# A change to a kernel

A Trainium2 kernel in Tile for eight cores. Each change is traced through the code before it is run; then its result is given, and at the end why.

## The inputs

From the reference program:

~~~python
kernel_name = 'mk_seq_postln_d1_jaxref_r4_feab58'
~~~

The reference program's inputs, by name, type and shape, before any split over the cores:

~~~text
L0_attn_x: bfloat16 [4, 2048, 256]
L0_attn_Wq: bfloat16 [256, 256]
L0_attn_bq: bfloat16 [256]
L0_attn_Wk: bfloat16 [256, 256]
L0_attn_bk: bfloat16 [256]
L0_attn_Wv: bfloat16 [256, 256]
L0_attn_bv: bfloat16 [256]
L0_attn_Wo: bfloat16 [256, 256]
L0_attn_bo: bfloat16 [256]
L0_ffn_w_gate: bfloat16 [704, 256]
L0_ffn_w_up: bfloat16 [704, 256]
L0_ffn_w_down: bfloat16 [256, 704]
~~~

## The kernel

This version passes the check below. Parts that the changes do not touch are left out, as marked.

~~~python
import numpy as np
import concourse.bass as bass
import concourse.tile as tile
from concourse import mybir
from concourse.libnrt import PhysicalAddress, get_dma_mask_from_physical, logical_to_physical_core_id
BF = mybir.dt.bfloat16
F32 = mybir.dt.float32
I16 = mybir.dt.int16
I32 = mybir.dt.int32
ALU = mybir.AluOpType
ACTF = mybir.ActivationFunctionType
# ... lines 12 to 18 stand in the diff
    x = ins["L0_attn_x"][:, :, :].rearrange("b n d -> (b n) d")
    out = outs[0][:, :, :].rearrange("b n d -> (b n) d")
# ... lines 21 to 33 stand in the diff
    def emit_all(slots):
        free = {k: [0.0] * v for k, v in slots.items()}
        eng, todo = {}, list(ops)
        while todo:
            best, cand = None, []
            for o in todo:
                if any(p["end"] is None for p in o["deps"]):
# ... lines 41 to 59 stand in the diff
        tc.sbuf_pool(name="work", bufs=4) as wp,
        tc.psum_pool(name="ps_s", bufs=2) as pss,
        tc.psum_pool(name="ps_o", bufs=1) as pso,
        tc.psum_pool(name="ps_t", bufs=1) as pst_,
# ... lines 64 to 118 stand in the diff
        mem = {}
        def psum(key, pool, shape, dt, tag):
# ... lines 121 to 127 stand in the diff
            for e in range(2):
                V.tensor_scalar(bqm[:, e, :], bf[:, 0, :], mk[:, e:e + 1], None, op0=ALU.mult)
        o_b = op(DV, 0.6, bias_copy, [o_bt], rel=("t",), pr=-3)
# ... lines 131 to 135 left out
        qgT = cp.tile([128, 2, 2, 64], BF, name="qgT")
        sqk = cp.tile([128, 2, 1152], BF, name="sqk")
        sqq = cp.tile([128, 2, 1024], BF, name="sqq")
# ... lines 139 to 145 stand in the diff
        def transposes(key, tiles, c):
            ps = psum(key, psy, [128, 128 * len(tiles)], BF, "y")
            for i, t in enumerate(tiles):
                T.transpose(ps[:, 128 * i:128 * i + 128], xt[:, t, 128 * c:128 * c + 128], ident[:])
        o_xT, o_k, o_q, o_v = {}, {}, {}, {}
        def x_to_T(i, tiles, n0, at):
            n = 128 * len(tiles)
            done = []
            for c in range(2):
                tr = op(PE, 0.11 * len(tiles), lambda c=c: transposes(("x", n0, c), tiles, c), acq=("y",), at=at, pr=-2)
                if c == 0:
                    done.append(op(DV, 0.07 + n / 1900, lambda c=c: V.tensor_copy(xT[:, c, n0:n0 + n], mem["x", n0, c][:]),
                                   [tr], rel=("y",), pr=-4))
                else:
                    done.append(op(AC, 0.1 + n / 1200, lambda c=c: S.activation(xT[:, c, n0:n0 + n], mem["x", n0, c][:], ACTF.Copy),
                                   [tr], rel=("y",), pr=-4))
            o_xT[i] = done
        def project_k(i, n0, n, pr):
            o_k[i] = []
            for c in range(2):
                m = op(PE, n / 600, lambda c=c: mm_proj(("k", n0, c), "k", xT, c, n0, n), o_xT[i], acq=("g",), pr=pr)
                if c == 0:
                    o = op(DV, 0.2 + n / 960, lambda c=c: V.tensor_scalar(
                        kT[:, c, n0:n0 + n], mem["k", n0, c][:, 0:n], bf[:, 1, c:c + 1], None, op0=ALU.add),
                        [m, o_b], rel=("g",), pr=pr)
                else:
                    o = op(AC, 0.15 + n / 1200, lambda c=c: S.activation(
                        kT[:, c, n0:n0 + n], mem["k", n0, c][:, 0:n], ACTF.Identity, bias=bf[:, 1, c:c + 1]),
                        [m, o_b], rel=("g",), pr=pr)
                o_k[i].append(o)
                sqs.append(op(PL, 0.1 + n * 0.0019, lambda c=c: G.tensor_tensor(
                    sqk[:, c, n0:n0 + n], kT[:, c, n0:n0 + n], kT[:, c, n0:n0 + n], op=ALU.mult), [o], pr=30))
# ... lines 178 to 199 stand in the diff
                                 rhs=w4["v"][:, k, :], start=k == 0, stop=k == 1, skip_group_check=True)
            def ev():
                pv = mem["v", t0][:].rearrange("p (t h d) -> p t h d", t=n, d=16)
                if t0 < 8:
                    S.activation(vx[:, t0:t1, :, 0:16], pv, ACTF.Copy)
# ... lines 205 to 212 stand in the diff
        def halo_mask():
            V.tensor_copy(hm[0:64, :], par[0:64, 0:1])
            V.tensor_copy(hm[64:128, :], par[64:128, 1:2])
        o_ones = op(PL, 2.1, lambda: G.memset(vx[:], 1.0), pr=-9)
        o_ws0 = op(PL, 0.6, lambda: G.memset(ws[:], 0.0), pr=-8)
        ws = cp.tile([128, 608], BF, name="ws")
        am = cp.tile([128, 44], F32, name="wam")
        sc = cp.tile([128, 44], F32, name="wsc")
# ... lines 221 to 227 left out
        def amax_w():
            V.tensor_reduce(out=am[:], in_=w3(wraw[:]), op=ALU.max, axis=AX.X, apply_absolute_value=True)
        def scale_w():
# ... lines 231 to 239 stand in the diff
        def floor_w():
            V.tensor_scalar(wm_[:].bitcast(I32), wv_[:].bitcast(I32), 0x7F800000, None, op0=ALU.bitwise_and)
            V.tensor_scalar(wm_[:], wm_[:], 1.0, 1.5 * 2.0 ** 22, op0=ALU.max, op1=ALU.mult)
        o = op(DV, 1.1, floor_w, [oa, ob], pr=-6)
        def round_w(E, c):
            E.tensor_tensor(wv_[:, c], wv_[:, c], wm_[:, c], op=ALU.add)
            E.tensor_tensor(wv_[:, c], wv_[:, c], wm_[:, c], op=ALU.subtract)
        def gate_up_w(m):
            V.tensor_tensor(wqz[0:96, 256 * m:256 * m + 256].rearrange("p (j b) -> p b j", j=16),
                            wv_[0:96, 256 * m:256 * m + 256].rearrange("p (b j) -> p b j", j=16),
                            bcw(sc[0:96, 16 * m:16 * m + 16], 96, 16), op=ALU.mult)
        def down_w(E, b0, b1):
            E.tensor_tensor(wqz[96:128, :].rearrange("p (j b) -> p b j", j=16)[:, b0:b1, :],
# ... lines 253 to 261 stand in the diff
                for k in range(2):
                    T.transpose(ps[:, 2 * m + k, :], wqz[0:88, 256 * m + 128 * k:256 * m + 128 * k + 128], ident[0:88, 0:88])
        def tr_d():
            ps = psum("wd", psy, [88, 8, 32], BF, "y")
            for c in range(8):
                T.transpose(ps[:, c, :], wqz[96:128, 88 * c:88 * c + 88], ident[96:128, 96:128])
        o = op(PE, 0.4, tr_gu, [oa], acq=("y",), pr=-6)
        oa = op(DV, 0.3, lambda: V.tensor_copy(ws[:, 0:352].rearrange("p (m n) -> p m n", m=4), mem["wt"][:]), [o, o_ws0],
                rel=("y",), pr=-6)
        o = op(PE, 0.5, tr_d, [oa2, ob], acq=("y",), pr=-6)
        ob = op(DV, 0.25, lambda: V.tensor_copy(ws[0:88, 352:608].rearrange("p (c n) -> p c n", c=8), mem["wd"][:]),
                [o, o_ws0], rel=("y",), pr=-6)
        def gather_w():
            with tc.collective(replica_groups=GROUP, shared_outs=[wall[:]], sems=1) as cc:
                inc = cc.remote_dma_broadcast_einops(wall[:], ws[:], remote_sem=cc.sems[0], repeat="R p f -> S p R f")
# ... lines 277 to 284 stand in the diff
        values(2, 4, -0.5, 0)
        project_k(1, 512, 512, 0.5)
        project_q(1, 512, 512, 1.5, xT, qT, sqq, o_xT[1])
        values(4, 6, 1.5, 1)
        values(6, 8, 2.5, 1)
        x_to_T(2, (8,), 1024, 7.0)
        project_k(2, 1024, 128, 3.5)
        values(8, 9, 3.5, 2)
        def tr_xg():
            ps = psum("xg", pst_, [128, 2, 64], BF, "t")
# ... lines 295 to 297 left out
        o = op(DV, 0.2, lambda: V.tensor_copy(xgT[:], mem["xg"][:]), [o], rel=("t",), pr=1)
        project_q("g", 0, 64, 2, xgT, qgT, sqg, [o])
        bop = cp.tile([1, 256], BF, name="bop")
        def mm_bop():
            ps = psum("bop", psy, [1, 256], F32, "y")
            for k in range(2):
                T.matmul(ps[:], lhsT=bqk[:, 2, k:k + 1], rhs=w4["o"][:, k, :], start=k == 0, stop=k == 1)
        o = op(PE, 0.5, mm_bop, [o_b], acq=("y",), pr=0, at=6.0)
        o_bop = op(DV, 0.35, lambda: V.tensor_add(bop[:], mem["bop"][:], bor[:]), [o], rel=("y",), pr=0)
        recv = cp.tile([128, 8, 8, 256], BF, name="recv")
        yo = cp.tile([128, 8, 256], BF, name="yo")
        x2s, xqs = {}, {}
        jb = lambda a: a.rearrange("p (j b) -> p j b", j=16)
# ... lines 311 to 327 stand in the diff
            def amax():
# ... lines 329 to 335 stand in the diff
                    V.reciprocal(small(K("ib"), nb, BF)[:], mem[K("sb")][:])
            def scaled():
                V.tensor_tensor(jb(small(K("v"), n, BF)[:]), jb(src()),
                                mem[K("ib")][:].unsqueeze(1).to_broadcast([128, 16, nb]), op=ALU.mult)
            def expo():
                V.tensor_scalar(small(K("m"), n, BF)[:].bitcast(I16), mem[K("v")][:].bitcast(I16), 0x7F80, None,
                                op0=ALU.bitwise_and)
# ... lines 343 to 345 left out
            def add(a, sub):
# ... lines 347 to 358 left out
            for i in range(halves):
# ... lines 360 to 362 left out
                done.append(op(PL, 0.1 + n / halves * 0.002, lambda i=i: dequant(16 * i // halves, 16 * (i + 1) // halves), [p], pr=pr))
# ... lines 364 to 366 left out
        oga = cp.tile([64, 8, 276], F32, name="oga")
        o17 = lambda a: a[:, 0:272].rearrange("p (h d) -> p h d", d=17)
        all_k = lambda: [o for i in range(2) for o in o_k[i]]
# ... lines 370 to 376 stand in the diff
                    T.matmul(pp[:, t], lhsT=kT[r, c, 128 * tt:128 * tt + 128], rhs=qgT[r, c, :, :],
                             start=True, stop=True, skip_group_check=True)
            def expo(c, g, th):
                pe = mem["pe", c, g, th] = wp.tile([128, 4, 2, 64], BF, name="pge", tag="pge", bufs=6)
                S.activation(pe[:], mem["gs", c, g, th][:], ACTF.Exp, scale=0.25)
            def pv(c, g):
                h0 = 8 * c + 2 * g
                og = psum(("og", c, g), pst_, [64, 2, 17], F32, "t")
                for e in range(2):
                    for t in range(8):
                        T.matmul(og[:, e, :], lhsT=mem["pe", c, g, t // 4][:, t % 4, e, :], rhs=vx[:, t, h0 + e, :],
                                 start=e == 0 and t == 0, stop=t == 7, skip_group_check=True)
            for c in range(2):
# ... lines 390 to 397 stand in the diff
            return done
        def bound(pr):
            srcs = []
            for c in range(2):
                for h in range(2):
                    srcs.append((2 * c + h, sqq[:, c, 512 * h:512 * h + 512]))
                    srcs.append((4 + 2 * c + h, sqk[:, c, 512 * h:512 * h + 512]))
            for c in range(2):
                srcs.append((8 + c, sqk[:, c, 1024:1152]))
                srcs.append((10 + c, sqg[:, c, :]))
            def mm():
                ps = psum("nrm", psy, [96, 512], F32, "y")
                for n, (i, a) in enumerate(srcs):
                    T.matmul(ps[:, 0:a.shape[-1]], lhsT=wind[:, 96 - 8 * i:192 - 8 * i], rhs=a, start=n == 0,
                             stop=n == len(srcs) - 1, skip_group_check=True)
            nr = cp.tile([96, 1], BF, name="nr")
            row = cp.tile([1, 12, 8], F32, name="row")
            red = cp.tile([1, 4, 16], F32, name="red")
            def to_row():
                T.matmul(psum("row", psy, [1, 96], F32, "y")[:], lhsT=nr[:], rhs=ident[0:96, 0:96], start=True, stop=True)
            def combine():
                r2 = lambda i: row[:, i:i + 4, :].rearrange("p (c h) d -> p c h d", h=2)
                f = lambda i: red[:, i, :].rearrange("p (c d) -> p c d", c=2)
                V.tensor_tensor(f(0), r2(0)[:, :, 0, :], r2(0)[:, :, 1, :], op=ALU.max)
                V.tensor_tensor(f(1), r2(4)[:, :, 0, :], r2(4)[:, :, 1, :], op=ALU.max)
# ... lines 423 to 429 stand in the diff
            o = op(DV, 1.0, combine, [o], pr=pr)
            o0 = op(PL, 0.1, lambda: G.memset(ogs[:, 272:276], 0.0), pr=pr)
            return op(DV, 0.1, lambda: V.tensor_reduce(out=ogs[0:1, 272:273], in_=red[:, 2, :], op=ALU.max, axis=AX.X), [o, o0], pr=pr)
        def gather_global():
            with tc.collective(replica_groups=GROUP, shared_outs=[oga[:]], sems=1) as cc:
                inc = cc.remote_dma_broadcast_einops(oga[:], ogs[:], remote_sem=cc.sems[0], repeat="R p f -> S p R f")
                cc.wait_inc(cc.sems[0], inc, acquire=[oga[:]])
            nc.sync.dma_start(out=ogr[:], in_=oga[:, bass.ds((pid // 2) * 2 + (pid + 1) % 2, 1), :].rearrange("p a f -> p (a f)"))
        def attention(j, pr, o_glob=None):
# ... lines 439 to 441 left out
            kdeps = [o for i in {qs // 512, (qs + 128) // 512, pk // 512} for o in o_k[i]]
            qdeps = o_q[qs // 512]
# ... lines 444 to 450 stand in the diff
                mm(pp[:, :, 0:128], slice(qs, qs + 128), slice(qs, qs + 128))
# ... lines 452 to 458 stand in the diff
                if c == 0:
                    mem["o", j] = pso.tile([128, 16, 17], F32, name="o_ps", tag="o")
                o_ps, pt = M("o"), M("pt")
                for h in range(8 * c, 8 * c + 8):
                    T.matmul(o_ps[:, h, :], lhsT=pt[:, h, 0:128], rhs=vx[:, j, h, :], start=h == 0, stop=False,
                             skip_group_check=True)
                for h in range(8 * c, 8 * c + 8):
                    T.matmul(o_ps[64:128, h, :], lhsT=pt[0:64, h, 128:192], rhs=vx[0:64, j + 1, h, :], start=False,
                             stop=True, skip_group_check=True)
                    T.matmul(o_ps[0:64, h, :], lhsT=pt[64:128, h, 128:192], rhs=vx[64:128, tp, h, :], start=False,
                             stop=True, skip_group_check=True)
            last, first = None, True
# ... lines 471 to 492 stand in the diff
                on = mem["on", j] = wp.tile([128, 256], BF, name="on", tag="on")
                V.tensor_tensor(on[:].rearrange("p (h d) -> p h d", d=16), src()[:, :, 0:16],
                                mem["rc", j][:].unsqueeze(2).to_broadcast([128, 16, 16]), op=ALU.mult)
            def tr():
                ps = psum(("tr", j), pst_, [128, 2, 128], BF, "t")
                for c in range(2):
# ... lines 499 to 505 stand in the diff
                T.matmul(y[:], lhsT=ident[:], rhs=xt[:, j, :], start=False, stop=False)
                for c in range(2):
# ... lines 508 to 515 stand in the diff
                return xqs[j][:]
# ... lines 517 to 572 stand in the diff
                o = op(PE, 0.4, lambda hf=hf: trh(hf), [qs_[hf]], acq=("t",), pr=pr)
                cps.append(op(AC, 0.5, lambda hf=hf: cph(hf), [o], rel=("t",), pr=pr))
# ... lines 575 to 581 stand in the diff
                             rhs=wall[0:88, :, 352 + 32 * c:384 + 32 * c], start=False, stop=c == 7)
            o = op(PE, 0.8, lambda: z_(0), [cps[0]], acq=("y",), pr=pr)
# ... lines 584 to 591 stand in the diff
        def hand_over(cc, sends, takes):
            for i in sends:
                t0, t1 = bounds[i]
                nc.sync.dma_start(out=ov[0][:, t0:t1, :], in_=yo[:, t0:t1, :])
            for arm in tc.SwitchCoreId([mybir.EngineType.Pool, mybir.EngineType.SP], n=256):
# ... lines 597 to 599 left out
                if rank:
                    mask = get_dma_mask_from_physical(int(arm) % 128, phys)
                    for i in sends:
                        t0, t1 = bounds[i]
                        cc.remote_dma(recv[:, rank, t0:t1, :], yo[:, t0:t1, :], remote_sem=cc.sems[i],
                                      pid=pa.pnc, routing_id=pa.rid, dma_engine_mask=mask)
                else:
                    if 0 in sends:
                        cc.wait_entry_barrier(synchronizes=[])
                    for i in takes:
                        t0, t1 = bounds[i]
# ... lines 611 to 614 left out
                        cc.wait_inc(cc.sems[i], cnt, acquire=[recv[:, :, t0:t1, :]])
                        for r in range(1, 8):
                            nc.sync.dma_start(out=ov[r][:, t0:t1, :], in_=recv[:, r, t0:t1, :])
# ... lines 618 to 620 left out
            opened["cc"] = opened["cm"].__enter__()
            hand_over(opened["cc"], (0,), ())
# ... lines 623 to 638 stand in the diff
            emit_all({"s": 2, "o": 1, "t": 1, "g": 2, "y": 2, "att": 4, "ffn": 4, "pge": 6})
~~~

## The check

Each version is built for the chip and then run in the instruction-level simulator with its race detector on. The run must end, and the outputs must be finite and agree with the reference within bounds. A version can fail by a data race, a semaphore race, a deadlock, NaN or inf, wrong values, a read of memory that it has not written, or a refusal by the build. The simulator fills memory that was never written with NaN and refuses most reads of bytes that still belong to an earlier tile. Tile gives a tile its slot at its first write; tiles of one tag take their slots in the order in which the code first writes them, while other ready work may be reordered; a deadlock over slots is found when the kernel is built.

## Change 1, to the kernel above

~~~diff
--- before.py
+++ after.py
@@ -12,7 +12,8 @@
 AX = mybir.AxisListType
 GROUP = [list(range(8))]
 def input_shard_spec():
-    return {}
+    rows = (("core_a", "core_b", "hbm"), None)
+    return {"L0_ffn_w_gate": rows, "L0_ffn_w_up": rows, "L0_ffn_w_down": rows}
 def kernel(tc, ins, outs):
     nc = tc.nc
     V, S, G, T = nc.vector, nc.scalar, nc.gpsimd, nc.tensor
@@ -21,13 +22,12 @@
     Wq, Wk, Wv, Wo = (ins["L0_attn_W" + c] for c in "qkvo")
     bq, bk, bv, bo = (ins["L0_attn_b" + c] for c in "qkvo")
     wg, wu, wd = ins["L0_ffn_w_gate"], ins["L0_ffn_w_up"], ins["L0_ffn_w_down"]
-    pid = nc.sync.partition_id()
-    pia = nc.scalar.partition_id()
     par_np = [[float(1 - r % 2), float(r % 2)] for r in range(8)]
     ET = mybir.EngineType
     ops = []
-    def op(e, d, fn, deps=(), acq=(), rel=(), pr=0.0, lat=0.2, at=0.0):
-        o = dict(e=e, d=d, fn=fn, deps=[p for p in deps if p is not None], acq=acq, rel=rel, pr=pr, lat=lat, at=at,
+    def op(e, d, fn, deps=(), acq=(), rel=(), pr=0.0, lat=0.2, at=0.0, opt=False):
+        d = d * 0.6 if e == "PE" else d
+        o = dict(e=e, d=d, fn=fn, deps=[p for p in deps if p is not None], acq=acq, rel=rel, pr=pr, lat=lat, at=at, opt=opt,
                  n=len(ops), end=None)
         ops.append(o)
         return o
@@ -41,19 +41,24 @@
                     continue
                 if any(len(free[a]) < o["acq"].count(a) for a in o["acq"]):
                     continue
-                t = max([eng.get(o["e"], 0.0), o["at"]] + [p["end"] + p["lat"] for p in o["deps"]]
+                t = max([eng.get(o["e"], 0.0), o["at"]] + [p["end"] + (p["lat"] if p["e"] != o["e"] else (0.14 if o["e"] == "DVE" else 0.0)) for p in o["deps"]]
                         + [sorted(free[a])[o["acq"].count(a) - 1] for a in o["acq"]])
                 cand.append((t, o))
             t0 = min(c[0] for c in cand)
-            t, o = min((c for c in cand if c[0] <= t0 + 0.3), key=lambda c: (c[1]["pr"], c[1]["n"]))
+            t, o = min((c for c in cand if c[0] <= t0 + WIN), key=lambda c: (c[1]["pr"], c[1]["n"]))
+            todo.remove(o)
+            if o["opt"] and t > o["at"] + 1.0:
+                o["end"] = t
+                continue
             o["end"] = t + o["d"]
             eng[o["e"]] = o["end"]
             for a in o["acq"]:
                 free[a].remove(min(free[a]))
             for a in o["rel"]:
                 free[a].append(o["end"] + 0.1)
-            todo.remove(o)
             o["fn"]()
+    WIN = 0.05
+    EARLY = 2
     PE, AC, DV, PL = "PE", "ACT", "DVE", "POOL"
     with (
         tc.sbuf_pool(name="const", bufs=1) as cp,
@@ -64,55 +69,55 @@
         tc.psum_pool(name="ps_g", bufs=2) as psg,
         tc.psum_pool(name="ps_y", bufs=2) as psy,
     ):
+        w4 = {nm: cp.tile([128, 2, 256], BF, name="w" + nm) for nm in "kqvo"}
+        wsrc = {"k": Wk, "q": Wq, "v": Wv, "o": Wo}
+        load_w = lambda eng, nm: eng.dma_start(out=w4[nm][:], in_=wsrc[nm][:, :].rearrange("(c p) n -> p c n", p=128))
         xt = cp.tile([128, 9, 256], BF, name="xt")
+        wraw = cp.tile([128, 704], BF, name="wraw")
+        V.memset(wraw[64:96, 0:512], 1.0)
+        V.memset(wraw[0:96, 512:704], 1.0)
+        pid = nc.sync.partition_id()
         nc.sync.dma_start(out=xt[:, 0:4, :], in_=x[bass.ds(pid * 1024, 512), :].rearrange("(t p) d -> p t d", p=128))
+        load_w(S, "k")
+        pia = nc.scalar.partition_id()
         S.dma_start(out=xt[:, 4:8, :], in_=x[bass.ds(pia * 1024 + 512, 512), :].rearrange("(t p) d -> p t d", p=128))
+        load_w(S, "q")
         ident = cp.tile([128, 128], BF, name="ident")
         wind = cp.tile([128, 192], BF, name="wind")
-        wraw = cp.tile([128, 704], BF, name="wraw")
         ones1 = cp.tile([1, 128], BF, name="ones1")
         neghalf = cp.tile([128, 1], F32, name="neghalf")
         mk = cp.tile([128, 2], F32, name="mk")
+        braw = cp.tile([6, 128], BF, name="braw")
+        xg = cp.tile([64, 256], BF, name="xg")
+        bor = cp.tile([1, 256], BF, name="bor")
         G.memset(ident[:], 1.0)
         G.affine_select(out=ident[:], in_=ident[:], compare_op=ALU.is_equal, fill=0.0,
                         base=0, pattern=[[-1, 128]], channel_multiplier=1)
-        w4 = {}
-        for nm, w, eng in (("q", Wq, S), ("k", Wk, S), ("v", Wv, G), ("o", Wo, G)):
-            w4[nm] = cp.tile([128, 2, 256], BF, name="w" + nm)
-            eng.dma_start(out=w4[nm][:], in_=w[:, :].rearrange("(c p) n -> p c n", p=128))
-        G.memset(wraw[0:96, 512:704], 1.0)
+        for i, b in enumerate((bq, bk, bv)):
+            G.dma_start(out=braw[2 * i:2 * i + 2, :], in_=b[:].rearrange("(c p) -> c p", p=128))
+        load_w(G, "v")
+        load_w(G, "o")
+        G.dma_start(out=bor[:], in_=bo[:].rearrange("(a n) -> a n", a=1))
         G.memset(neghalf[:], -0.5)
         G.memset(ones1[:], 1.0)
+        V.memset(wind[:], 0.0)
         V.tensor_reduce(out=mk[:, 0:1], in_=ident[:].rearrange("p (g e d) -> p g e d", g=4, e=2)[:, :, 0, :],
                         op=ALU.add, axis=AX.XY)
         V.tensor_reduce(out=mk[:, 1:2], in_=ident[:].rearrange("p (g e d) -> p g e d", g=4, e=2)[:, :, 1, :],
                         op=ALU.add, axis=AX.XY)
-        G.memset(wind[:], 0.0)
         V.tensor_reduce(out=wind[:, 96:104], in_=ident[:].rearrange("p (h d) -> p h d", d=16), op=ALU.max, axis=AX.X)
-        braw = cp.tile([6, 128], BF, name="braw")
-        for i, b in enumerate((bq, bk, bv)):
-            S.dma_start(out=braw[2 * i:2 * i + 2, :], in_=b[:].rearrange("(c p) -> c p", p=128))
-        for j in range(2):
-            for k, w in enumerate((wg, wu)):
-                nc.sync.dma_start(
-                    out=wraw[44 * j:44 * j + 44, 256 * k:256 * k + 256],
-                    in_=w[:, :].rearrange("(b j) h -> j b h", j=16)[bass.ds(pid * 2 + j, 1), :, :].rearrange("a b h -> (a b) h"))
-            nc.sync.dma_start(
-                out=wraw[96 + 16 * j:112 + 16 * j, :],
-                in_=wd[:, :].rearrange("(b j) i -> j b i", j=16)[bass.ds(pid * 2 + j, 1), :, :].rearrange("a b i -> (a b) i"))
-        nc.sync.dma_start(out=wraw[88:96, 0:512], in_=wg[0:16, :].rearrange("(p a) h -> p (a h)", a=2))
+        nc.sync.dma_start(out=wraw[0:88, 0:256], in_=wg[:, :])
+        nc.sync.dma_start(out=wraw[0:88, 256:512], in_=wu[:, :])
+        nc.sync.dma_start(out=wraw[96:128, :], in_=wd[:, :])
         nxt = ((pid + 1) % 8) * 1024
         prv = ((pid * 16 + 127) % 128) * 64
         gof = (pid // 2) * 2048
         nc.sync.dma_start(out=xt[0:64, 8, :], in_=x[bass.ds(nxt, 64), :])
         nc.sync.dma_start(out=xt[64:128, 8, :], in_=x[bass.ds(prv, 64), :])
-        xg = cp.tile([64, 256], BF, name="xg")
-        bor = cp.tile([1, 256], BF, name="bor")
+        nc.sync.dma_start(out=xg[:], in_=x[bass.ds(gof, 64), :])
         tab = nc.inline_tensor(np.array(par_np, dtype=np.float32).reshape(8, 1, 2).repeat(128, axis=1).copy())
         par = cp.tile([128, 2], F32, name="par")
         nc.sync.dma_start(out=par[:], in_=tab[bass.ds(pid, 1), :, :].rearrange("a p c -> (a p) c"))
-        nc.sync.dma_start(out=xg[:], in_=x[bass.ds(gof, 64), :])
-        S.dma_start(out=bor[:], in_=bo[:].rearrange("(a n) -> a n", a=1))
         bqk = cp.tile([128, 3, 2], BF, name="bqk")
         bf = cp.tile([128, 3, 2], F32, name="bf")
         bqm = cp.tile([128, 2, 2], F32, name="bqm")
@@ -121,7 +126,7 @@
             mem[key] = pool.tile(shape, dt, name=tag + "_ps", tag=tag)
             return mem[key]
         o_bt = op(PE, 0.1, lambda: T.transpose(psum("b", pst_, [128, 6], BF, "t")[:], braw[:], ident[0:6, 0:6]),
-                  acq=("t",), pr=-3, at=4.5)
+                  acq=("t",), pr=-3, at=6.0)
         def bias_copy():
             V.tensor_copy(bf[:].rearrange("p i c -> p (i c)"), mem["b"][:])
             V.tensor_copy(bqk[:].rearrange("p i c -> p (i c)"), mem["b"][:])
@@ -139,7 +144,7 @@
         sqg = cp.tile([128, 2, 64], BF, name="sqg")
         sqs = []
         def mm_proj(key, nm, src, c, n0, n):
-            ps = psum(key, psg, [128, 512], F32, "g")
+            ps = psum(key, psg if nm == "k" else pss, [128, 512], F32, "g" if nm == "k" else "s")
             for k in range(2):
                 T.matmul(ps[:, 0:n], lhsT=w4[nm][:, k, 128 * c:128 * c + 128], rhs=src[:, k, n0:n0 + n],
                          start=k == 0, stop=k == 1)
@@ -178,22 +183,24 @@
         def project_q(i, n0, n, pr, src=None, dst=None, sq=None, deps=()):
             o_q[i] = []
             for c in range(2):
-                m = op(PE, n / 600, lambda c=c: mm_proj(("q", i, c), "q", src, c, n0, n), deps, acq=("g",), pr=pr)
+                m = op(PE, n / 600, lambda c=c: mm_proj(("q", i, c), "q", src, c, n0, n), deps, acq=("s",), pr=pr)
                 a = op(DV, 0.2 + n / 960, lambda c=c: V.tensor_scalar(
                     dst[:, c, 0, n0:n0 + n], mem["q", i, c][:, 0:n], mk[:, 0:1], bqm[:, 0, c:c + 1], op0=ALU.mult, op1=ALU.add),
                     [m, o_b], pr=pr)
                 b = op(AC, 0.15 + n / 1200, lambda c=c: S.activation(
                     dst[:, c, 1, n0:n0 + n], mem["q", i, c][:, 0:n], ACTF.Identity, bias=bqm[:, 1, c:c + 1], scale=mk[:, 1:2]),
-                    [m, o_b], pr=pr)
-                d = op(AC, 0.1 + n / 1200, lambda c=c: S.activation(
-                    sq[:, c, n0:n0 + n], mem["q", i, c][:, 0:n], ACTF.Square, bias=bf[:, 0, c:c + 1]),
-                    [a, b], rel=("g",), pr=pr)
+                    [m, o_b, a], rel=("s",), pr=pr)
+                def square(c=c):
+                    v = sq[:, c, n0:n0 + n]
+                    G.tensor_tensor(v, dst[:, c, 0, n0:n0 + n], dst[:, c, 1, n0:n0 + n], op=ALU.add)
+                    G.tensor_tensor(v, v, v, op=ALU.mult)
+                o_sq = op(PL, 0.3 + n * 0.0038, square, [a, b], pr=30)
                 o_q[i] += [a, b]
-                sqs.append(d)
+                sqs.append(o_sq)
         def values(t0, t1, pr, i):
             n = t1 - t0
             def mm():
-                ps = psum(("v", t0), psg, [128, 256 * n], F32, "g")
+                ps = psum(("v", t0), pso, [128, 256 * n], F32, "o")
                 for t in range(t0, t1):
                     for k in range(2):
                         T.matmul(ps[:, 256 * (t - t0):256 * (t - t0) + 256], lhsT=xT[:, k, 128 * t:128 * t + 128],
@@ -205,8 +212,8 @@
                 else:
                     V.tensor_scalar(vx[:, t0:t1, :, 0:16], pv, hm[:, 0:1], None, op0=ALU.mult)
                     V.tensor_scalar(vx[:, 8, :, 16:17], vx[:, 8, :, 16:17], hm[:, 0:1], None, op0=ALU.mult)
-            m = op(PE, 0.43 * n, mm, o_xT[i], acq=("g",), pr=pr)
-            o = op(AC if t0 < 8 else DV, 0.07 + n * 0.22, ev, [m, o_hm], rel=("g",), pr=pr)
+            m = op(PE, 0.43 * n, mm, o_xT[i], acq=("o",), pr=pr)
+            o = op(AC if t0 < 8 else DV, 0.07 + n * 0.22, ev, [m, o_hm], rel=("o",), pr=pr)
             for t in range(t0, t1):
                 o_v[t] = o
         hm = cp.tile([128, 1], F32, name="hm")
@@ -231,9 +238,8 @@
             V.tensor_scalar(sc[:], am[:], 1.0 / 6.0, 1e-12, op0=ALU.mult, op1=ALU.max)
             V.reciprocal(iv[:], sc[:])
             V.tensor_scalar(iv[:], iv[:], 1.0 - 2.0 ** -22, None, op0=ALU.mult)
-            V.tensor_scalar(sc[96:128, :], sc[96:128, :], 0.5, None, op0=ALU.mult)
         A, B = slice(0, 512), slice(512, 704)
-        o = op(DV, 0.85, amax_w, pr=-6, at=6.5)
+        o = op(DV, 0.85, amax_w, pr=-6, at=5.0)
         o = op(DV, 1.0, scale_w, [o], pr=-6)
         oa = op(DV, 0.7, lambda: V.tensor_tensor(w3(wv_[:, A]), w3(wraw[:, A]), bcw(iv[:, 0:32], 128, 32), op=ALU.mult), [o], pr=-6)
         ob = op(PL, 0.5, lambda: G.tensor_tensor(w3(wv_[:, B]), w3(wraw[:, B]), bcw(iv[:, 32:44], 128, 12), op=ALU.mult), [o], pr=-6)
@@ -253,9 +259,9 @@
                             w3(wv_[96:128, :])[:, b0:b1, :], bcw(sc[96:128, b0:b1], 32, b1 - b0), op=ALU.mult)
         oa = op(DV, 1.3, lambda: round_w(V, A), [o], pr=-6)
         ob = op(PL, 1.1, lambda: round_w(G, B), [o], pr=-6)
-        ob = op(PL, 1.6, lambda: down_w(G, 16, 44), [oa, ob], pr=-6)
-        oa = op(DV, 0.7, lambda: (gate_up_w(0), gate_up_w(1)), [oa], pr=-6)
-        oa2 = op(DV, 0.35, lambda: down_w(V, 0, 16), [oa], pr=-6)
+        oa2 = oa
+        oa = op(DV, 0.75, lambda: (gate_up_w(0), gate_up_w(1)), [oa], pr=-6)
+        oa2 = op(DV, 0.85, lambda: down_w(V, 0, 44), [oa, ob], pr=-6)
         def tr_gu():
             ps = psum("wt", psy, [128, 4, 88], BF, "y")
             for m in range(2):
@@ -277,8 +283,8 @@
                 cc.wait_inc(cc.sems[0], inc, acquire=[wall[:]])
         o_wall = op(PL, 1.5, gather_w, [oa, ob], pr=-6, lat=10.0)
         o_hm = op(DV, 0.15, halo_mask, pr=-1, at=7.0)
-        x_to_T(0, (0, 1, 2, 3), 0, 3.8)
-        x_to_T(1, (4, 5, 6, 7), 512, 4.0)
+        x_to_T(0, (0, 1, 2, 3), 0, 3.6)
+        x_to_T(1, (4, 5, 6, 7), 512, 4.4)
         project_k(0, 0, 512, -1)
         project_q(0, 0, 512, -1, xT, qT, sqq, o_xT[0])
         values(0, 2, -0.5, 0)
@@ -311,17 +317,18 @@
         def small(key, n, dt=F32):
             mem[key] = wp.tile([128, n], dt, name=key[0], tag=key[0])
             return mem[key]
-        def layer_norm(src, dep, key, pr):
+        def layer_norm(src, dep, key, pr, shift=True):
             o = op(DV, 0.35, lambda: V.bn_stats(small(("st" + key[0], key), 6)[:], src()), [dep], pr=pr)
             o = op(DV, 0.08, lambda: V.bn_aggr(small(("mv" + key[0], key), 2)[:], mem["st" + key[0], key][:]), [o], pr=pr)
             def f():
                 mv = mem["mv" + key[0], key]
                 rs = small(("rs" + key[0], key), 1)
-                nm = small(("nm" + key[0], key), 1)
                 G.tensor_scalar(rs[:], mv[:, 1:2], 1e-5, None, op0=ALU.add)
                 G.tensor_tensor(rs[:], rs[:], neghalf[:], op=ALU.pow)
-                G.tensor_scalar(nm[:], mv[:, 0:1], rs[:, 0:1], -1.0, op0=ALU.mult, op1=ALU.mult)
-            return op(PL, 1.1, f, [o], pr=pr)
+                if shift:
+                    nm = small(("nm" + key[0], key), 1)
+                    G.tensor_scalar(nm[:], mv[:, 0:1], rs[:, 0:1], -1.0, op0=ALU.mult, op1=ALU.mult)
+            return op(PL, 1.1 if shift else 0.8, f, [o], pr=pr)
         def quant(src, nb, nm, j, dep, pr, dst, halves):
             n = 16 * nb
             K = lambda a: (a + nm, j)
@@ -329,7 +336,7 @@
                 V.tensor_reduce(out=small(K("am"), nb)[:], in_=src().rearrange("p (j b) -> p b j", j=16), op=ALU.max,
                                 axis=AX.X, apply_absolute_value=True)
             def scale():
-                V.tensor_scalar(small(K("sb"), nb, BF)[:], mem[K("am")][:], 1.0 / 6.0, 1e-12 if nm == "x" else 2e-12,
+                V.tensor_scalar(small(K("sb"), nb, BF)[:], mem[K("am")][:], 1.0 / 6.0, 1e-12,
                                 op0=ALU.mult, op1=ALU.max)
             def inv():
                 with nc.allow_low_precision(reason="bf16 scales"):
@@ -370,7 +377,7 @@
         def global_block(pr):
             done = []
             def scores(c, g, th):
-                pp = psum(("gs", c, g, th), pss, [128, 4, 2, 64], F32, "s")
+                pp = psum(("gs", c, g, th), (pss, psg)[th], [128, 4, 2, 64], F32, "sg"[th])
                 r = slice(32 * g, 32 * g + 32)
                 for t in range(4):
                     tt = 4 * th + t
@@ -390,8 +397,9 @@
                 for g in range(4):
                     es = []
                     for th in range(2):
-                        m = op(PE, 0.5, lambda c=c, g=g, th=th: scores(c, g, th), o_q["g"] + all_k(), acq=("s",), pr=pr)
-                        es.append(op(AC, 0.5, lambda c=c, g=g, th=th: expo(c, g, th), [m], acq=("pge",), rel=("s",), pr=pr))
+                        m = op(PE, 0.5, lambda c=c, g=g, th=th: scores(c, g, th), o_q["g"] + all_k(), acq=("sg"[th],), pr=pr)
+                        es.append(op(AC, 0.5, lambda c=c, g=g, th=th: expo(c, g, th), [m], acq=("pge",), rel=("sg"[th],), pr=pr))
+                        exps.append(es[-1])
                     p = op(PE, 0.9, lambda c=c, g=g: pv(c, g), es + [o_v[t] for t in range(8)], acq=("t",), rel=("pge", "pge"), pr=pr)
                     done.append(op(DV, 0.1, lambda c=c, g=g: V.tensor_copy(
                         o17(ogs)[:, 8 * c + 2 * g:8 * c + 2 * g + 2, :], mem["og", c, g][:]), [p], rel=("t",), pr=pr))
@@ -423,7 +431,7 @@
                 V.tensor_tensor(f(0), f(0), row[:, 10:12, :], op=ALU.max)
                 V.tensor_tensor(f(1), f(1), row[:, 8:10, :], op=ALU.max)
                 V.tensor_tensor(f(2), f(0), f(1), op=ALU.mult)
-            o = op(PE, 4.5, mm, sqs, acq=("y",), pr=pr)
+            o = op(PE, 3.5, mm, sqs, acq=("y",), pr=pr)
             o = op(DV, 0.65, lambda: V.tensor_reduce(out=nr[:], in_=mem["nrm"][:], op=ALU.max, axis=AX.X), [o], rel=("y",), pr=pr)
             o = op(PE, 0.1, to_row, [o], acq=("y",), pr=pr)
             o = op(DV, 0.2, lambda: V.tensor_copy(row[:].rearrange("p a b -> p (a b)"), mem["row"][:]), [o], rel=("y",), pr=pr)
@@ -444,7 +452,7 @@
             vdeps = [o_v[j], o_v[j + 1], o_v[tp]]
             M = lambda a: mem[a, j]
             def scores(c, g):
-                pp = psum(("s", j, c, g), pss, [128, 2, 192], F32, "s")
+                pp = psum(("s", j, c, g), (pss, psg)[g % 2], [128, 2, 192], F32, "sg"[g % 2])
                 r = slice(32 * g, 32 * g + 32)
                 mm = lambda o, kk, qq: T.matmul(o, lhsT=kT[r, c, kk], rhs=qT[r, c, :, qq], start=True, stop=True,
                                                 skip_group_check=True)
@@ -452,7 +460,7 @@
                 mm(pp[0:64, :, 128:192], slice(qs + 128, qs + 192), slice(qs + 64, qs + 128))
                 mm(pp[64:128, :, 128:192], slice(pk, pk + 64), slice(qs, qs + 64))
             def expo(c, g):
-                if c == 0 and g == 0:
+                if ("pt", j) not in mem:
                     mem["pt", j] = wp.tile([128, 16, 192], BF, name="pt", tag="pt")
                 S.activation(M("pt")[:, 8 * c + 2 * g:8 * c + 2 * g + 2, :], mem["s", j, c, g][:], ACTF.Exp, scale=0.25)
             def pv(c):
@@ -471,22 +479,26 @@
             for c in range(2):
                 es = []
                 for g in range(4):
-                    m = op(PE, 0.4, lambda c=c, g=g: scores(c, g), kdeps + qdeps, acq=("s", "att") if first else ("s",), pr=pr)
-                    es.append(op(AC, 0.4, lambda c=c, g=g: expo(c, g), [m], rel=("s",), pr=pr))
+                    m = op(PE, 0.4, lambda c=c, g=g: scores(c, g), kdeps + qdeps, acq=("sg"[g % 2], "att") if first else ("sg"[g % 2],), pr=pr)
+                    es.append(op(AC, 0.38, lambda c=c, g=g: expo(c, g), [m], rel=("sg"[g % 2],), pr=pr))
+                    exps.append(es[-1])
                     first = False
                 last = op(PE, 0.6, lambda c=c: pv(c), es + vdeps + [last], acq=("o",) if c == 0 else (), pr=pr)
             src = lambda: M("o")
             rel = ("o",)
             if j == 0:
+                def keep():
+                    mem["osb"] = cp.tile([128, 16, 17], F32, name="osb")
+                    V.tensor_copy(mem["osb"][:], M("o")[:])
                 def merge():
-                    osb = mem["osb"] = cp.tile([128, 16, 17], F32, name="osb")
+                    osb = mem["osb"]
                     t1 = cp.tile([64, 272], F32, name="t1")
-                    V.tensor_copy(osb[64:128], M("o")[64:128])
                     V.tensor_tensor(t1[:], ogs[:, 0:272], ogr[:, 0:272], op=ALU.add)
                     V.tensor_scalar(t1[:], t1[:], par[0:64, 0:1], None, op0=ALU.mult)
-                    V.scalar_tensor_tensor(osb[0:64], M("o")[0:64], par[0:64, 1:2],
+                    V.scalar_tensor_tensor(osb[0:64], osb[0:64], par[0:64, 1:2],
                                            t1[:].rearrange("p (h d) -> p h d", d=17), op0=ALU.mult, op1=ALU.add)
-                last = op(DV, 1.2, merge, [last, o_glob], rel=("o",), pr=pr)
+                last = op(DV, 0.4, keep, [last], rel=("o",), pr=pr)
+                last = op(DV, 1.0, merge, [last, o_glob], pr=pr)
                 src = lambda: mem["osb"]
                 rel = ()
             def norm():
@@ -499,7 +511,7 @@
                     T.transpose(ps[:, c, :], M("on")[:, 128 * c:128 * c + 128], ident[:])
             def cpy():
                 mem["oT", j] = wp.tile([128, 2, 128], BF, name="oT", tag="oT")
-                S.activation(M("oT")[:], M("tr")[:], ACTF.Copy)
+                V.tensor_copy(M("oT")[:], M("tr")[:])
             def y_():
                 y = psum(("y", j), psy, [128, 256], F32, "y")
                 T.matmul(y[:], lhsT=ones1[:], rhs=bop[:], start=True, stop=False)
@@ -508,8 +520,8 @@
                     T.matmul(y[:], lhsT=M("oT")[:, c, :], rhs=w4["o"][:, c, :], start=False, stop=c == 1)
             def x2():
                 x2s[j] = cp.tile([128, 256], BF, name=f"x2_{j}")
-                S.activation(x2s[j][:].rearrange("p (j b) -> p b j", j=16), M("y")[:].rearrange("p (b j) -> p b j", j=16),
-                             ACTF.Identity, bias=mem["nma", ("a", j)][:, 0:1], scale=mem["rsa", ("a", j)][:, 0:1])
+                V.tensor_scalar(x2s[j][:].rearrange("p (j b) -> p b j", j=16), M("y")[:].rearrange("p (b j) -> p b j", j=16),
+                                mem["mva", ("a", j)][:, 0:1], mem["rsa", ("a", j)][:, 0:1], op0=ALU.subtract, op1=ALU.mult)
             def xq():
                 if j not in xqs:
                     xqs[j] = cp.tile([128, 256], BF, name=f"xq_{j}")
@@ -517,56 +529,69 @@
             o = op(DV, 0.2, lambda: V.reciprocal(small(("rc", j), 16)[:], src()[:, :, 16]), [last], pr=pr)
             o = op(DV, 0.35, norm, [o], rel=rel, pr=pr)
             o = op(PE, 0.2, tr, [o], acq=("t",), pr=pr)
-            o = op(AC, 0.28, cpy, [o], rel=("t",), pr=pr)
+            o = op(DV, 0.22, cpy, [o], rel=("t",), pr=pr)
             o = op(PE, 0.9, y_, [o, o_bop], acq=("y",), pr=pr)
-            o = layer_norm(lambda: M("y")[:], o, ("a", j), pr)
-            o = op(AC, 0.5, x2, [o], rel=("y", "att"), pr=pr)
+            o = layer_norm(lambda: M("y")[:], o, ("a", j), pr, False)
+            o = op(DV, 0.52, x2, [o], rel=("y", "att"), pr=pr)
             return quant(lambda: x2s[j][:], 16, "x", j, o, pr, xq, 1)
-        def ffn(j, deps, pr):
+        def ffn(j, deps, pr, by_tanh, tab):
             M = lambda a: mem[a, j]
             def tr():
                 ps = psum(("tq", j), pst_, [128, 2, 128], BF, "t")
                 for c in range(2):
                     T.transpose(ps[:, c, :], xqs[j][:, 128 * c:128 * c + 128], ident[:])
             def cpy():
-                mem["xqT", j] = wp.tile([128, 2, 128], BF, name="xqT", tag="xqT")
-                mem["h", j] = wp.tile([128, 704], BF, name="h", tag="h")
+                mem["xqT", j] = wp.tile([128, 2, 128], BF, name="xqT", tag="xqT", bufs=8)
                 S.activation(M("xqT")[:], M("tq")[:], ACTF.Copy)
             def mm(key, off, hf):
                 ps = psum((key, j, hf), psg, [128, 352], F32, "g")
                 for k in range(2):
                     T.matmul(ps[:], lhsT=M("xqT")[:, k, :], rhs=wall[:, 4 * hf:4 * hf + 4, off + 88 * k:off + 88 * k + 88],
                              start=k == 0, stop=k == 1)
+            half = lambda t, hf: jb(t[:])[:, :, 22 * hf:22 * hf + 22].rearrange("p j b -> p b j")
+            bj = lambda t: t[:].rearrange("p (b j) -> p b j", j=16)
+            def wide(key):
+                if (key, j) not in mem:
+                    mem[key, j] = wp.tile([128, 704], BF, name=key, tag=key, bufs=8)
+                return M(key)
+            def silu(hf):
+                S.activation(half(wide("sg"), hf), bj(mem["gp", j, hf]), ACTF.Silu)
             def tanh(hf):
                 mem["th", j, hf] = wp.tile([128, 352], BF, name="th", tag="th")
                 S.activation(mem["th", j, hf][:], mem["gp", j, hf][:], ACTF.Tanh, scale=0.5)
-            def silu(hf):
-                mem["sg", j, hf] = wp.tile([128, 352], BF, name="sg", tag="sg")
-                V.scalar_tensor_tensor(mem["sg", j, hf][:], mem["th", j, hf][:], 1.0, mem["gp", j, hf][:], op0=ALU.add, op1=ALU.mult)
-            def prod(hf):
-                V.tensor_tensor(M("h")[:, 352 * hf:352 * hf + 352], mem["sg", j, hf][:], mem["up", j, hf][:], op=ALU.mult)
-            o = op(PE, 0.2, tr, deps, acq=("t", "ffn"), pr=pr)
+            def gate(hf):
+                V.scalar_tensor_tensor(half(wide("sg"), hf), bj(mem["th", j, hf]), 1.0, bj(mem["gp", j, hf]),
+                                       op0=ALU.add, op1=ALU.mult)
+            def ucopy(hf):
+                S.activation(half(wide("us"), hf), bj(mem["up", j, hf]), ACTF.Copy, scale=0.5 if by_tanh else 1.0)
+            def prod():
+                V.tensor_tensor(M("sg")[:], M("sg")[:], M("us")[:], op=ALU.mult)
+            o = op(PE, 0.2, tr, deps, acq=("t",), pr=pr)
             o0 = op(AC, 0.28, cpy, [o], rel=("t",), pr=pr)
             hs = []
             for hf in range(2):
-                g = op(PE, 0.45, lambda hf=hf: mm("gp", 0, hf), [o0, o_wall], acq=("g",), pr=pr)
-                u = op(PE, 0.45, lambda hf=hf: mm("up", 176, hf), [o0, o_wall], acq=("g",), pr=pr)
-                t = op(AC, 0.35, lambda hf=hf: tanh(hf), [g], pr=pr)
-                s_ = op(DV, 0.44, lambda hf=hf: silu(hf), [t], rel=("g",), pr=pr)
-                hs.append(op(DV, 0.44, lambda hf=hf: prod(hf), [s_, u], rel=("g",), pr=pr))
+                g = op(PE, 0.6, lambda hf=hf: mm("gp", 0, hf), [o0, o_wall, tab], acq=("g",), pr=pr)
+                u = op(PE, 0.6, lambda hf=hf: mm("up", 176, hf), [o0, o_wall, tab], acq=("g",), pr=pr)
+                if by_tanh:
+                    t = op(AC, 0.36, lambda hf=hf: tanh(hf), [g], pr=pr)
+                    exps.append(t)
+                    hs.append(op(DV, 0.5, lambda hf=hf: gate(hf), [t], rel=("g",), pr=pr))
+                else:
+                    t = op(AC, 0.36, lambda hf=hf: silu(hf), [g] + hs[-1:], rel=("g",), pr=pr)
+                hs += [t, op(AC, 0.36, lambda hf=hf: ucopy(hf), [u, t], rel=("g",), pr=pr)]
             def hq():
                 if ("hq", j) not in mem:
                     mem["hq", j] = wp.tile([128, 704], BF, name="hq", tag="hq")
                 return M("hq")[:]
-            first = op(DV, 0.0, lambda: None, hs, pr=pr, lat=0.0)
-            qs_ = quant(lambda: M("h")[:], 44, "h", j, first, pr, hq, 2)
+            first = op(DV, 0.45, prod, hs, acq=("ffn",), pr=pr)
+            qs_ = quant(lambda: M("sg")[:], 44, "h", j, first, pr, hq, 2)
             cps = []
             def trh(hf):
                 ps = psum(("th_", j, hf), pst_, [88, 4, 128], BF, "t")
                 for c in range(4):
                     T.transpose(ps[:, c, :], M("hq")[:, 352 * hf + 88 * c:352 * hf + 88 * c + 88], ident[:])
             def cph(hf):
-                if hf == 0:
+                if ("hqT", j) not in mem:
                     mem["hqT", j] = wp.tile([88, 8, 128], BF, name="hqT", tag="hqT")
                 S.activation(M("hqT")[:, 4 * hf:4 * hf + 4, :], mem["th_", j, hf][:], ACTF.Copy)
             for hf in range(2):
@@ -575,7 +600,8 @@
             def z_(hf):
                 if hf == 0:
                     z = psum(("z", j), psy, [128, 256], F32, "y")
-                    T.matmul(z[:], lhsT=ident[:], rhs=x2s[j][:], start=True, stop=False)
+                    T.matmul(z[:].rearrange("p (b j) -> p b j", j=16), lhsT=ident[:],
+                             rhs=x2s[j][:].rearrange("p (j b) -> p b j", j=16), start=True, stop=False)
                 z = M("z")
                 for c in range(4 * hf, 4 * hf + 4):
                     T.matmul(z[:].rearrange("p (r n) -> p r n", r=8), lhsT=M("hqT")[:, c, :],
@@ -584,8 +610,7 @@
             o = op(PE, 0.7, lambda: z_(1), [o, cps[1]], pr=pr)
             o = layer_norm(lambda: M("z")[:], o, ("f", j), pr)
             def out_():
-                S.activation(yo[:, j, :].rearrange("p (b j) -> p j b", j=16), M("z")[:].rearrange("p (j b) -> p j b", j=16),
-                             ACTF.Identity, bias=mem["nmf", ("f", j)][:, 0:1], scale=mem["rsf", ("f", j)][:, 0:1])
+                S.activation(yo[:, j, :], M("z")[:], ACTF.Identity, bias=mem["nmf", ("f", j)][:, 0:1], scale=mem["rsf", ("f", j)][:, 0:1])
             return op(AC, 0.5, out_, [o], rel=("y", "ffn"), pr=pr)
         ov = out.rearrange("(r t p) d -> r p t d", r=8, p=128)
         bounds = [(1, 5), (5, 8), (0, 1)]
@@ -623,16 +648,26 @@
         def last_sends():
             hand_over(opened["cc"], (1, 2), (0, 1, 2))
             opened["cm"].__exit__(None, None, None)
-        order = (1, 2, 3, 4, 5, 6, 7)
-        fin = {}
+        warm = cp.tile([128, 512], BF, name="warm")
+        V.memset(warm[:], 0.0)
+        def heat():
+            T.matmul(psy.tile([128, 512], F32, name="heat", tag="y")[:], lhsT=warm[:, 0:128], rhs=warm[:], start=True, stop=True)
+        exps, fin, atts = [], {}, {}
+        for i in range(9):
+            op(PE, 0.6, heat, acq=("y",), rel=("y",), pr=60, at=0.9 + 0.4 * i, opt=True)
+        for i in range(34):
+            op(PE, 0.4, heat, acq=("y",), rel=("y",), pr=60, at=10 + 1.3 * i, opt=True)
+        gl = global_block(10)
+        o_bound = bound(13)
+        o_glob = op(PL, 1.5, gather_global, gl + [o_bound], pr=-1, lat=12.0)
+        order = (1, 2, 3, 4, 5, 6, 7, 0)
         for n, j in enumerate(order):
-            a = attention(j, 4 * n + 4)
-            fin[j] = ffn(j, a, 4 * n + 5)
-        gl = global_block(18)
-        o_bound = bound(17)
-        o_glob = op(PL, 1.5, gather_global, gl + [o_bound], pr=-1, lat=12.0)
-        a = attention(0, 32, o_glob)
-        fin[0] = ffn(0, a, 33)
+            atts[j] = attention(j, 4 * n + 4, o_glob)
+        for n, j in enumerate(order[:EARLY]):
+            fin[j] = ffn(j, atts[j], 4 * n + 5, True, None)
+        o_tab = op(AC, 1.3, lambda: None, exps, pr=50)
+        for n, j in enumerate(order[EARLY:]):
+            fin[j] = ffn(j, atts[j], 4 * (n + EARLY) + 5, False, o_tab)
         o_send = op(PL, 2.0, first_sends, [fin[j] for j in (1, 2, 3, 4)] + [o_glob], pr=50)
         op(PL, 2.0, last_sends, list(fin.values()) + [o_send], pr=90)
         with tc.manual_schedule(engines={ET.PE, ET.Activation, ET.DVE, ET.Pool}):
~~~

### Trace

1. The hunks in diff order.
- `input_shard_spec`: gate, up and down weights are row-sharded over the cores.
- `op`/`emit_all`: new times, `opt` ops, `WIN`, `EARLY`.
- Loads: reordered; `wraw` gets memsets and three whole DMAs.
- `mm_proj`, `project_q`, `values`: q moves to tag "s", v to tag "o"; squares move to Pool.
- Weight preparation: the 0.5 on `sc[96:128]` goes; `down_w(V, 0, 44)`.
- `layer_norm`: `shift`; `quant`: one epsilon.
- Global and local scores alternate tags "s" and "g".
- Attention 0: `keep` and `merge`; `cpy` and `x2` go to DVE.
- `ffn`: `sg` and `us` of [128, 704] with `bufs=8`, `xqT` with `bufs=8`, Silu or Tanh.
- `z_`, `out_`: natural order. Tail: `warm`, `heat`, `o_tab`, new order.

2. Sharding shapes. The old gate load took `(b j) h` with j=16 and 44 rows per j, so the weight has 704 rows; an eighth is 88, matching `wraw[0:88, 0:256]`. The old down load had 16 rows for each j, 256 in all; an eighth is 32, matching `wraw[96:128, :]`. The axis names' mapping to ranks is not printed.

3. Does `wraw` have unwritten bytes? `V.memset(wraw[64:96, 0:512], 1.0)` covers rows 88 to 95 and `V.memset(wraw[0:96, 512:704], 1.0)` the right part. The DMAs overlap only rows 64 to 87, a write after a write that Tile orders. Closed.

4. Hidden order. Core r now holds hidden rows 88r to 88r+87. Half `hf` of `gp` is four cores, 352 columns, exactly 22 natural blocks of 16. `half` writes block b, lane j to j-major columns 22hf..22hf+21 of 44. First: hidden 0 goes to j=0, b=0; hidden 352 to j=0, b=22; hidden 703 to j=15, b=43. `quant` reads `p (j b) -> p b j`, so its blocks are natural. `hq` columns 88c..88c+87 are j=2c and 2c+1; `down_w` writes `wqz[96:128]` j-major and `tr_d` cuts the same 88. The contraction agrees.

5. Output order. Core r's down rows are outputs 32r..32r+31, so `z` viewed as `(r n)` is natural. The residual `x2s` is j-major, and its new rearranged `rhs` and output put it in natural order. `out_` no longer permutes. Closed.

6. Factor 0.5. Tanh gives (th+1)·g, twice silu; `ucopy` scales by 0.5 when `by_tanh`, by 1.0 for Silu. The removal of the 0.5 in `sc` and of 2e-12 match. `x2` computes (y − mean)·rstd with `subtract` then `mult`, one PSUM tensor input and two [P,1] scalars, legal on DVE.

7. Squares. `dst[..0..] + dst[..1..]` is q·(mk0+mk1) plus the bias, since `bqm` holds bias times each mask. Both are in SBUF, so Pool may read them, and its in-place square touches each core's own partitions. `o_sq` depends on `[a, b]`. Closed.

8. PSUM slots. Banks are 2+1+1+2+2 = 8, unchanged; `values` is [128, 512] fp32, one bank. The new dependency of `b` on `a` makes `rel=("s",)` at `b` cover both readers. `heat` has no reader, and its slot passes from PE to PE in queue order. Closed.

9. Can the `g` slots lock in `ffn`? An up tile frees only through `ucopy`, which needs `t`, which needs the gate matmul. Gate and up have the same deps and time, so the smaller `n`, the gate, goes first: g0, u0, g1, u1. Silu for half 1 waits for `ucopy` of half 0, whose matmul was emitted before g1. Every holder can release. `first`, which takes "ffn", comes after both halves and holds no `g`. Eight `sg` and `us` tiles for eight j never reuse a slot. Closed.

10. `o_tab` waits for all exps, including attention 0's, which need k, q, "att", an "s" or "g" slot and a `pt` slot. `keep` releases "o" before `merge` waits for `o_glob`. No late ffn is needed by an attention. Only `first` takes "att", so later scores may run ahead and their `expo` calls write `pt`; with eight j and four slots the older `pv` calls free slots through PE and DVE, needing no later exp. No cycle is shown.

11. SBUF space. The growth is `sg` 8·1408 = 11264, `us` 11264, `xqT` 4·512 = 2048 and `warm` 1024, less `h` 5632, the old `sg` 2816 and `nma` 128: 17024 bytes per partition. That is large enough to add up. The Trainium skill's SBUF page gives 224 KiB active, less 16 KiB of DMA-descriptor scratch: 208 KiB, 212992 bytes.

12. Const pool, rounding to 32 bytes; sizes of tiles whose allocation is left out come from their uses.
- `w4` 4096, `xt` 4608, `wraw` 1408: 10112.
- `ident` 256, `wind` 384, `ones1` 256, `braw` 256, `xg` 512, `bor` 512, six small 192: 2368.
- `xT` 4608, `kT` 4608, `qT` 8192, `xgT` 256, `qgT` 512, `sqk` 4608, `sqq` 4096, `sqg` 256, `vx` 4896, `hm` 32: 32064.
- `ws` 1216, `am`, `sc`, `iv` 576, `wv_` 2816, `wm_` 2816, `wqz` 1408, `wall` 9728: 18560.
- `bop` 512, `recv` 32768, `yo` 4096: 37376.
- `ogs` and `ogr` 2240, `oga` 8832, `nr`, `row`, `red` 672, `osb` and `t1` 2176, `x2` and `xq` 8192, `warm` 1024: 23136.
Sum 123616.

13. Work pool, four buffers unless given.
- `pt` 24576, `pge` 6144, `rc` 256, `on` 2048, `oT` 2048: 35072.
- Statistics, seven tags: 896. `xqT` 4096, `th` 2816.
- `sg` and `us` 22528, `hq` 5632, `hqT` 8192.
- Quant x 1152·4 = 4608; quant h 3200·4 = 12800.
Sum 96640.

14. The total is 220256 bytes, 7264 above 212992. Subtracting step 11's growth gives 203232 for the version before, which fits, so the sum agrees with a passing build. Could the left-out allocations hide 7 KiB? `wv_`, `wm_` and `wqz` together are 7040 bytes, still short of the excess; of the large ones `recv`, `pt`, `oga`, `sg` and `us` are printed, `wall` and `qT` are not. Whether the builder reuses dead const tiles, or reserves a smaller scratch, is not printed.

15. Weighing. Layout, scaling, slots and dependencies all close. The one thing that does not close is space: `wide` with `bufs=8` twice takes the pools past the usable partition by about 7 KiB. That would be met at the build, before any run. The forecast is a refusal for lack of SBUF, with real doubt because several allocations are unseen; failing that, a pass is the likely outcome.

Verdict before the run: the build refuses it (chance of passing: 42 in 100).

### Result

The version was refused by the build.

~~~text
ValueError: Not enough space for pool "work" with 94.375 kb per partition, max_allocated=0 in MemoryType.SB. There was 87.125 kb per partition left
Pool allocated at kernel.py:78
~~~

## Trying a fix

Steps 11 to 14 found it: step 13's 96640 bytes are the 94.375 kb of pool "work", against 87.125 kb left, 7424 bytes too many. `hq` can reuse `us`, dead after `prod`, and `xqT` can reuse `xqs`, dead after `tr`: 5632 and 4096 bytes.

~~~diff
--- before.py
+++ after.py
@@ -542,6 +542,6 @@
                     T.transpose(ps[:, c, :], xqs[j][:, 128 * c:128 * c + 128], ident[:])
             def cpy():
-                mem["xqT", j] = wp.tile([128, 2, 128], BF, name="xqT", tag="xqT", bufs=8)
-                S.activation(M("xqT")[:], M("tq")[:], ACTF.Copy)
+                mem["xqT", j] = xqs[j][:].rearrange("p (c n) -> p c n", c=2)
+                S.activation(M("xqT"), M("tq")[:], ACTF.Copy)
             def mm(key, off, hf):
                 ps = psum((key, j, hf), psg, [128, 352], F32, "g")
@@ -582,5 +582,5 @@
             def hq():
                 if ("hq", j) not in mem:
-                    mem["hq", j] = wp.tile([128, 704], BF, name="hq", tag="hq")
+                    mem["hq", j] = M("us")
                 return M("hq")[:]
             first = op(DV, 0.45, prod, hs, acq=("ffn",), pr=pr)
~~~

The work pool falls to 86912 bytes, 84.875 kb, under 87.125 kb. Each reused tile is rewritten only after its last printed reader, along existing dependencies, and no tag gets fewer buffers, so no slot wait is added. The risks are an unseen reader of `xqs`, and faults the refusal hid: the shard axes' order, a race, or a slot deadlock in the manual schedule. Steps 2 to 10 found none, so a pass is likelier. Chance of passing: 72 in 100.

The patched version passed the check.

The run confirms that the total now fits and that nothing hidden behind the refusal fails the check; the patched version was not run on a chip. The patch cures the fault and gives up no part of the change: all eight `sg` and `us` tiles stay, and the printed dependencies already order both rewrites. Neither hunk alone would free enough. That `xqs` has no reader in the left-out lines remains a guess. No other printed place needs mending.

## Why change 1 failed

A pool is reserved whole when it is opened, each tag at its largest tile times its own `bufs`, and it must fit in what the earlier pools left. Before the change `tr` took "ffn", so at most four blocks had ffn tiles alive, and four buffers of `h` and `xqT` were enough. The change moves "ffn" to `prod`; `sg`, `us` and `xqT`, which are written before it, then get eight buffers each, while `th` keeps four.

On a chip. The build refuses this version, so no program exists and nothing reaches a chip.

The trace in hindsight. Steps 11 to 14 decided it, and their sums hold. Step 12's 123616 is 160 bytes below the 123776 that a limit of 212992 implies, and step 14's excess of 7264 is that much short of the true one. Step 12 inferred several sizes, such as `wall`, `wv_` and `wm_`, from uses because their allocations are left out. The result settles step 14's doubts: neither unseen reuse of const tiles nor a smaller scratch rescued the build. The runs showed no second fault, and the patched version keeps the sharding, layout, scaling and `g`-slot code that steps 2 to 9 examined, the axis names that step 2 left open included.

To carry over. When a change adds tags, widens tiles or raises `bufs`, multiply the bytes of each tag's largest tile by that tag's own `bufs`, add this up over all SBUF pools that are open together, the const pool included, and compare the sum with the 208 KiB per partition left after the scratch.
